# A change to a kernel

A Trainium2 kernel in raw Bass. Each change is traced through the code before it is run; then its result is given, and at the end why.

## The inputs

From the reference program:

~~~python
kernel_name = 'mk_seq_postln_d1_jaxref_r4_b7ea01'
_drawn_inputs = setup_inputs
def setup_inputs(seed: int=0):
    np.random.seed(seed)
    _w = jnp.asarray
    def _L0_attn_setup():
        import jax, jax.numpy as jnp
        import numpy as np
        key = jax.random.key(seed)
        k1, k2, k3 = jax.random.split(key, 3)
        B, S, D, N = (2, 512, 256, 16)
        H = D // N
        x = jax.random.normal(k1, (B, S, D), dtype=jnp.float32)
        W_qkv = jax.random.normal(k2, (N, D, 3 * H), dtype=jnp.float32) / np.sqrt(D).astype(np.float32)
        W_out = jax.random.normal(k3, (N, H, D), dtype=jnp.float32) / np.sqrt(D).astype(np.float32)
        return {'x': x, 'W_qkv': W_qkv, 'W_out': W_out}
    _L0_attn_in = _L0_attn_setup()
    def _L0_ffn_setup():
        import jax, jax.numpy as jnp
        import numpy as np
        B, S, D = (4, 512, 256)
        P = 9
        DM = D // 4
        EPS = 1e-05
        def _mix(x, mix_kernel):
            xp = jnp.pad(x, ((0, 0), (1, 1), (0, 0)))
            return mix_kernel[0] * xp[:, :-2] + mix_kernel[1] * xp[:, 1:-1] + mix_kernel[2] * xp[:, 2:]
        def _layernorm(h, gamma, beta):
            mu = jnp.mean(h, axis=-1, keepdims=True)
            var = jnp.var(h, axis=-1, keepdims=True)
            return (h - mu) * jax.lax.rsqrt(var + EPS) * gamma + beta
        key = jax.random.key(seed)
        ks = jax.random.split(key, 12)
        sc_in = 1.0 / np.sqrt(D)
        sc_mid = 1.0 / np.sqrt(DM)
        return {'x': jax.random.normal(ks[0], (B, S, D), dtype=jnp.float32), 'mix_kernel': jax.random.normal(ks[1], (3, D), dtype=jnp.float32) * 0.5, 'W1': jax.random.normal(ks[2], (P, D, DM), dtype=jnp.float32) * sc_in, 'b1': jnp.zeros((P, DM), dtype=jnp.float32), 'W2': jax.random.normal(ks[3], (P, DM, D), dtype=jnp.float32) * sc_mid, 'b2': jnp.zeros((P, D), dtype=jnp.float32), 'Wo1': jax.random.normal(ks[4], (D, DM), dtype=jnp.float32) * sc_in, 'bo1': jnp.zeros((DM,), dtype=jnp.float32), 'Wo2': jax.random.normal(ks[5], (DM, P), dtype=jnp.float32) * sc_mid, 'bo2': jnp.zeros((P,), dtype=jnp.float32), 'gamma': jnp.ones((D,), dtype=jnp.float32), 'beta': jnp.zeros((D,), dtype=jnp.float32)}
    _L0_ffn_in = _L0_ffn_setup()
    _d = {'L0_attn_x': _L0_attn_in['x'], 'L0_attn_W_qkv': _L0_attn_in['W_qkv'], 'L0_attn_W_out': _L0_attn_in['W_out'], 'L0_ffn_mix_kernel': _L0_ffn_in['mix_kernel'], 'L0_ffn_W1': _L0_ffn_in['W1'], 'L0_ffn_b1': _L0_ffn_in['b1'], 'L0_ffn_W2': _L0_ffn_in['W2'], 'L0_ffn_b2': _L0_ffn_in['b2'], 'L0_ffn_Wo1': _L0_ffn_in['Wo1'], 'L0_ffn_bo1': _L0_ffn_in['bo1'], 'L0_ffn_Wo2': _L0_ffn_in['Wo2'], 'L0_ffn_bo2': _L0_ffn_in['bo2'], 'L0_ffn_gamma': _L0_ffn_in['gamma'], 'L0_ffn_beta': _L0_ffn_in['beta']}
    _x0 = _d['L0_attn_x']
    _d['L0_attn_x'] = jax.random.normal(jax.random.fold_in(jax.random.key(seed), 1), (8, 1024, 256), dtype=_x0.dtype)
    del _x0
    return _d
def setup_inputs(seed=0):
    import zlib
    import numpy as np
    out = dict(_drawn_inputs(seed))
    spreads = {'L0_ffn_b1': (0.0, 0.1),
     'L0_ffn_b2': (0.0, 0.1),
     'L0_ffn_bo1': (0.0, 0.1),
     'L0_ffn_bo2': (0.0, 0.1),
     'L0_ffn_gamma': (1.0, 0.2),
     'L0_ffn_beta': (0.0, 0.1)}
    factors = {}
    for name, (base, spread) in spreads.items():
        noise = np.random.default_rng([zlib.crc32(name.encode()), seed]).standard_normal(out[name].shape)
        drawn = base * np.exp(spread * noise) if base else spread * noise
        out[name] = jnp.asarray(drawn.astype(out[name].dtype))
    for name, factor in factors.items():
        out[name] = (out[name] * factor).astype(out[name].dtype)
    return out
~~~

## The kernel

This version passes the check below. Parts that the changes do not touch are left out, as marked.

~~~python
from contextlib import ExitStack
import concourse.bass as bass
from concourse import mybir
ALU = mybir.AluOpType
ACT = mybir.ActivationFunctionType
AX_X = mybir.AxisListType.X
F32 = mybir.dt.float32
BF16 = mybir.dt.bfloat16
P = 128
BATCH, SEQ, D = 8, 1024, 256
HEADS, HD = 16, 16
KC = D // P
TILES = SEQ // P
CHUNK = 512
CHUNKS = SEQ // CHUNK
CT = CHUNK // P
QUAD = 4
QUADS = HEADS // QUAD
# ... lines 19 to 21 left out
TROWS = len(TERMS) * HD
# ... lines 23 to 27 left out
OW = 2 * HD
VBLOCKS = QUAD * VW // HD
VBLOCK = (0, 2, 3, 5)
RUNS = 64
SENDS = QUAD + 2
PATHS, DM = 9, 64
WEIGHT_DMAS = 16 * (4 + 3 * KC + 2 * ((PATHS + 1) * DM // P - 1) + 5)
PIECE = [(0, 1, 2), (3, 4, 5), (6, 7)]
def identity(eng, tile, done):
    eng.memset(tile[:, :], 0.0).then_inc(done, 1)
    eng.wait_ge(done, 1)
    eng.affine_select(out=tile[:, :], in_=tile[:, :], compare_op=ALU.not_equal, fill=1.0,
                      base=0, pattern=[[-1, P]], channel_multiplier=1).then_inc(done, 1)
# ... lines 41 to 45 left out
        for dst, first, part in ((qs, 0, pq), (ks, HEADS * HD, pk)):
# ... lines 47 to 54 left out
def project_stage(nc, x, w_qkv, wsum, wout, load_weights, w_loaded_all, qk_parts, v_rows, consts, quads):
    with ExitStack() as ctx:
        def sb(name, shape, dt):
            return ctx.enter_context(nc.sbuf_tensor(name, shape, dt))
        def pb(name, shape, dt):
            return ctx.enter_context(nc.psum_tensor(name, shape, dt))
        def sem(name):
            return ctx.enter_context(nc.semaphore(name))
# ... lines 63 to 88 left out
        xt_kept = sem("p_xt_kept")
# ... lines 90 to 98 left out
        with nc.Block() as block:
            @block.sync
            def _(sp):
# ... lines 102 to 108 left out
                def store(b, c):
                    u = b * CHUNKS + c
                    for m in range(QKM):
                        sp.wait_ge(lo_done, u * QKM + m + 1)
                        sp.dma_start(qk_parts[b, m * P:(m + 1) * P, :, c * CHUNK:(c + 1) * CHUNK],
                                     parts[:, c, m, :, :]).then_inc(parts_stored[c], 16)
                    sp.wait_ge(v_kept, 2 * u + 2)
                    sp.dma_start(v_rows[b].rearrange("t p v -> p t v")[:, c * CT:(c + 1) * CT, 0:D],
                                 v_sb[:, c, :, :])\
                        .then_inc(v_stored[c], 16)
# ... lines 119 to 142 left out
            def _(pool):
# ... lines 144 to 149 left out
                pool.affine_select(out=mask16[:, :, :], in_=mask16[:, :, :], compare_op=ALU.is_ge, fill=NEG,
                                   base=0, pattern=[[0, QUAD], [-1, P]], channel_multiplier=1).then_inc(const_done, 1)
# ... lines 152 to 192 left out
            def _(act):
                def keep_x(b, c):
                    act.wait_ge(xt_made, b * CHUNKS + c + 1)
                    act.activation(x_t[:, c, :, :], ps_t[:, :, :], ACT.Copy).then_inc(xt_kept, 1)
# ... lines 197 to 222 left out
                act.activation(wsum[:, :], ps_v[:, 0, 0, 0:P], ACT.Copy).then_inc(wsum_kept, 1)
            @block.tensor
            def _(pe):
                pe.wait_ge(ident_done, 2)
                pe.wait_ge(w_packed, 3 * KC)
                def transposes(b, c):
                    pe.wait_ge(x_loaded[c], 16 * b + 16)
                    pe.wait_ge(xt_kept, b * CHUNKS + c)
                    for k in range(KC):
                        for t in range(CT):
                            ins = pe.transpose(ps_t[:, k, t * P:(t + 1) * P],
                                               x_rows[:, c, t, k * P:(k + 1) * P], ident[:, :])
                    ins.then_inc(xt_made, 1)
                def turn(b, end):
                    for c in range(CHUNKS):
# ... lines 238 to 242 left out
                        pe.wait_ge(xt_kept, u + 1)
                        for m in range(QKM):
                            if not isinstance(u, int) or u:
                                pe.wait_ge(rest_done, (u - 1) * QKM + m + 1)
                            for k in range(KC):
                                last = pe.matmul(ps_qk[:, m, :], wqk[:, k, m, :], x_t[:, c, k, :],
                                                 start=(k == 0), stop=(k == KC - 1))
                            last.then_inc(qk_made, 1)
                        pe.wait_ge(v_kept, 2 * u)
                        for r in range(2):
                            for t in range(2):
                                for k in range(KC):
                                    s = (2 * r + t) * P
                                    last = pe.matmul(ps_v[:, r, t, :], x_t[:, c, k, s:s + P], wv[:, k, :],
                                                     start=(k == 0), stop=(k == KC - 1))
                            last.then_inc(v_made, 1)
# ... lines 259 to 272 left out
class Residual:
    def __init__(self, nc, ctx, inputs, load_in, heads_out):
        def sb(name, shape):
            return ctx.enter_context(nc.sbuf_tensor(name, shape, F32))
        def sem(name):
            return ctx.enter_context(nc.semaphore(name))
# ... lines 279 to 298 left out
        self.aw_stored = sem("a_aw_stored")
# ... lines 300 to 319 left out
    def invert(self, dve, b):
        dve.wait_ge(self.sums_loaded, 16 * (b + 1))
        dve.reciprocal(self.inv[:, 0, :], self.sums[:, :]).then_inc(self.inv_made, 1)
        dve.wait_ge(self.inv_made, b + 1)
        dve.tensor_tensor(self.inv[:, 1, :], self.inv[:, 0, :], self.wsum[:, :], ALU.mult)\
           .then_inc(self.inv_done, 1)
    def load_terms(self, sp, b):
        if not (isinstance(b, int) and b == 0):
            sp.wait_ge(self.aw_done, TILES * b)
            sp.sem_inc(self.carrier, 1)
        self.load_in(sp, b)
        sp.wait_ge(self.inv_done, b + 1)
        sp.dma_start(self.part_rows.rearrange("r (k q) -> (r k) q", q=P), self.inv[:, 1, :])\
            .then_inc(self.inv_stored, 16)
        sp.wait_ge(self.inv_stored, 16 * (b + 1))
        spread = self.part_rows.rearrange("(t r) (o d) -> r o t d", t=TILES, o=1)
        for r in range(P // HD):
            sp.dma_start(self.inv_in[r * HD:(r + 1) * HD, :, :],
                         spread[r].broadcast_to((HD, TILES, D))).then_inc(self.inv_loaded, 16)
    def add_tiles(self, pool, b, tiles):
        pool.wait_ge(self.in_loaded, 32 * (b + 1))
        pool.wait_ge(self.inv_loaded, 16 * (P // HD) * (b + 1))
        if tiles[0] == 0 and not (isinstance(b, int) and b == 0):
            pool.wait_ge(self.aw_stored, 16 * b)
        for i in tiles:
            pool.tensor_tensor(self.a_in[:, i, :], self.a_in[:, i, :], self.inv_in[:, i, :], ALU.mult)\
                .then_inc(self.scaled, 1)
        for i in tiles:
            pool.wait_ge(self.scaled, TILES * b + i + 1)
            pool.tensor_tensor(self.aw_sb[:, i, :], self.a_in[:, i, :], self.x_in[:, i, :], ALU.add)\
                .then_inc(self.aw_done, 1)
    def store_sum(self, sp, b):
        sp.wait_ge(self.aw_done, TILES * (b + 1))
        sp.sem_inc(self.carrier, 1)
        sp.dma_start(self.aw_rows[b].rearrange("(t p) d -> p t d", p=P), self.aw_sb[:, :, :])\
            .then_inc(self.aw_stored, 16)
def attend_stage(nc, qk_parts, v_rows, residual, consts, quads):
    with ExitStack() as ctx:
        def sb(name, shape, dt):
            return ctx.enter_context(nc.sbuf_tensor(name, shape, dt))
        def pb(name, shape, dt):
            return ctx.enter_context(nc.psum_tensor(name, shape, dt))
        def sem(name):
            return ctx.enter_context(nc.semaphore(name))
# ... lines 364 to 428 left out
        def part(share, g):
            n = len(share)
            at = sorted(([2, 4, 2, 4, 1, 4] + n * [4])[:n])
# ... lines 432 to 436 left out
        with nc.Block() as block:
            @block.sync
            def _(sp):
# ... lines 440 to 445 left out
                def turn(b, last):
                    for j in range(QUADS):
# ... lines 448 to 453 left out
                        if later or j:
                            before, jb = (b, j - 1) if j else (b - 1, QUADS - 1)
# ... lines 456 to 495 left out
            def _(act):
                def keep_o(t, e, c, gone):
# ... lines 498 to 501 left out
                    act.activation(o_sb[:, e, :, c * runs:(c + 1) * runs],
                                   ps_o[:, :].rearrange("p (i r) -> p r i", r=RUNS), ACT.Copy).then_inc(o_kept, 1)
# ... lines 504 to 507 left out
                def turn(b):
                    for j in range(QUADS):
                        t = QUADS * b + j
                        for st, (c, kt) in enumerate(STEPS):
# ... lines 512 to 514 left out
                            for h in range(QUAD):
                                n = QUAD * st + h
                                act.wait_ge(scores, QUAD * NST * t + n + 1)
                                act.activation(probs[:, st % PB, h, 0:width], ps_s[:, n % BANKS, 0:width],
                                               ACT.Exp, scale=SCALE).then_inc(exps[h % 2], 1)
# ... lines 520 to 528 left out
            def _(dve):
# ... lines 530 to 534 left out
                def split_max(v):
# ... lines 536 to 538 left out
                    dve.tensor_scalar(mrow[:, 0, :], src, -1.0, None, ALU.mult).then_inc(max_split, 1)
                    dve.wait_ge(max_split, 4 * v + 1)
                    dve.scalar_tensor_tensor(out=mrest[:, :], in0=src, scalar=-1.0, in1=mrow[:, 0, :],
                                             op0=ALU.mult, op1=ALU.subtract).then_inc(max_split, 1)
# ... lines 543 to 573 left out
            def _(pe):
                def rows(v, j, i):
                    heads, qt = UNITS[i]
                    first = isinstance(v, int) and v == 0
# ... lines 578 to 584 left out
                    for mask, products in banks(i):
                        for k, (out, h, s) in enumerate(products):
                            wide = out.shape[1]
                            last = pe.matmul(out, qs[0:TROWS, j, h, q], ks[0:TROWS, j, h, s:s + wide],
                                             start=k == 0, stop=mask is None)
                        if mask is not None:
                            n = mask.shape[1] if qt < 2 else 1
                            copies = mask16[:, 0:n, :] if qt < 2 else mask16[:, 0, :]
                            last = pe.matmul(mask, ident16[:, :], copies, start=False, stop=True)
                    last.then_inc(rows_made, 1)
# ... lines 595 to 601 left out
                def products(t, j, st):
# ... lines 603 to 610 left out
                    for h in range(QUAD):
                        last = pe.matmul(ps_o[h * OW:(h + 1) * OW, off:CHUNK], vblocks(vq)[:, j, kt, VBLOCK[h] * HD:(VBLOCK[h] + 2) * HD],
                                         probs[:, st % PB, h, 0:width],
                                         start=(kt == 0), stop=(kt == CT * (c + 1) - 1))
                    last.then_inc(pv_done, 1)
                def turn(b, last):
                    for j in range(QUADS):
# ... lines 618 to 620 left out
                        before = not (isinstance(t, int) and t == 0)
# ... lines 622 to 653 left out
def feed_stage(nc, residual, weights, w_loaded, out):
    with ExitStack() as ctx:
        def sb(name, shape, dt):
            return ctx.enter_context(nc.sbuf_tensor(name, shape, dt))
        def pb(name, shape, dt):
            return ctx.enter_context(nc.psum_tensor(name, shape, dt))
        def sem(name):
            return ctx.enter_context(nc.semaphore(name))
        w1_sb, w2_sb, wo2_sb, bias, mixk, row = weights
        PATHS, DM = w1_sb.shape[2] - 1, w1_sb.shape[3]
        MC = w2_sb.shape[1]
        LAST = MC - 1
# ... lines 666 to 677 left out
        x1_t = sb("f_x1_t", [P, KC, SEQ + 2], F32)
        xm = sb("f_xm", [P, 2, KC, SEQ], F32)
        mixa = sb("f_mixa", [P, KC, 2, SEQ], F32)
# ... lines 681 to 686 left out
        hid = sb("f_hid", [P, MC, CHUNK], F32)
        hm = sb("f_hm", [P, 2, MC, CHUNK], F32)
# ... lines 689 to 691 left out
        pick = sb("f_pick", [P, CT, PATHS], BF16)
        pick_t = sb("f_pick_t", [P, CHUNK], BF16)
        y = sb("f_y", [P, CT, D], F32)
        z = sb("f_z", [P, CT, D], F32)
        xb = sb("f_xb", [P, CT, D], F32)
        st_b = sb("f_st_b", [P, CT, 6], F32)
# ... lines 698 to 703 stand in the diff
        ps_k = pb("f_ps_k", [P, CHUNK], F32)
        ps_o = pb("f_ps_o", [P, 2, 2, D], F32)
        ps_c = pb("f_ps_c", [P, CHUNK], F32)
        ps_pick = ps_c[:, CHUNK // 2:CHUNK].bitcast(BF16)
        mask_banks = [ps_h[:, 0, :], ps_h[:, 1, :], ps_k[:, :], ps_h[:, 1, :], ps_k[:, :]]
        const_done = sem("f_const_done")
        pool_const = sem("f_pool_const")
        ones_done = sem("f_ones_done")
        bcast_made = sem("f_bcast_made")
        bcast_kept = sem("f_bcast_kept")
        aw_loaded = [sem(f"f_aw_loaded{e}") for e in range(2)]
# ... lines 715 to 720 stand in the diff
        mix0_done = sem("f_mix0_done")
        xm_done = sem("f_xm_done")
        chain = sem("f_chain")
        h_made = sem("f_h_made")
        h_kept = sem("f_h_kept")
# ... lines 726 to 730 left out
        hm_done = sem("f_hm_done")
        o_made = sem("f_o_made")
        y_done = sem("f_y_done")
        xb_done = sem("f_xb_done")
        carrier = sem("f_carrier")
# ... lines 736 to 747 stand in the diff
            for e in range(2):
                turn(BATCH - 2 + e, e, e == 1)
        with nc.Block() as block:
            @block.sync
            def _(sp):
                def store(b, c):
                    sp.wait_ge(res_done, CHUNKS * b + c + 1)
                    sp.dma_start(out[b].rearrange("(t p) d -> p t d", p=P)[:, c * CT:(c + 1) * CT, :],
                                 res[:, c, :, :]).then_inc(stored, 16)
                def turn(b, e, last):
                    if not isinstance(b, int) or b + 2 < BATCH:
# ... lines 759 to 766 stand in the diff
                sp.wait_ge(residual.aw_stored, 16 * (BATCH - 2))
                for b in range(2):
# ... lines 769 to 780 stand in the diff
                pool.memset(ones[:, :], 1.0).then_inc(ones_done, 1)
                identity(pool, ident, const_done)
                pool.memset(widen[:, :, :], 0.0).then_inc(pool_const, 1)
                pool.memset(half[:, :], -0.5).then_inc(pool_const, 1)
                pool.memset(pick_t[:, :], 0.0).then_inc(pool_const, 1)
                for k in range(KC):
                    pool.memset(x1_t[:, k, 0:SEQ + 2:SEQ + 1], 0.0).then_inc(pool_const, 1)
                for p in range(PATHS):
                    pool.memset(prio[:, p:p + 1], float(PATHS - p)).then_inc(pool_const, 1)
                pool.wait_ge(const_done, 2)
                pool.tensor_copy(ident16[:, :], ident[:, :]).then_inc(pool_const, 1)
                pool.wait_ge(pool_const, 4 + KC + PATHS)
# ... lines 793 to 800 stand in the diff
                def scale_a(before):
                    rsqrt(before + 1, ve_a[:, :], rs_a[:, :], TILES)
# ... lines 803 to 831 stand in the diff
                    act.wait_ge(bcast_made, i + 1)
                    act.activation(gb[:, i, :], ps_h[:, i, 0:D], ACT.Copy).then_inc(bcast_kept, 1)
# ... lines 834 to 843 stand in the diff
                    ins.then_inc(x1_done, 1)
                def keep_transposed(b, g):
                    act.wait_ge(xm_done, KC * b)
                    for k in range(KC):
# ... lines 848 to 889 stand in the diff
                links = [0]
                def link(ins, turn):
                    base, total = turn
                    links[0] += 1
                    ins.then_inc(chain, 1)
                    dve.wait_ge(chain, base + links[0])
                def statistics(src, tiles, st, mv, ve, at, nm=None):
                    for i in range(tiles):
                        ins = dve.bn_stats(st[:, i, :], src[:, i, :])
                    link(ins, at)
                    dve.sem_inc(carrier, 1)
                    for i in range(tiles):
                        ins = dve.bn_aggr(mv[:, i, :], st[:, i, :])
                    link(ins, at)
                    if nm is not None:
                        dve.tensor_scalar(nm, mv[:, :, 0], -1.0, None, ALU.mult)
                    dve.tensor_scalar(ve, mv[:, :, 1], EPS, None, ALU.add).then_inc(ve_done, 1)
                def layernorm(e, loads, at):
                    dve.wait_ge(aw_loaded[e], loads)
                    dve.sem_inc(carrier, 1)
                    statistics(aw[:, e, :, :], TILES, st_a, mv_a, ve_a[:, :], at, nm_a[:, :])
                def mix(b, e, k, at):
                    dve.wait_ge(mix0_done, KC * b + k + 1)
                    link(dve.scalar_tensor_tensor(out=mixa[:, k, 1, :], in0=x1_t[:, k, 1:SEQ + 1],
                                                  scalar=mixk[:, 1, k:k + 1], in1=mixa[:, k, 0, :],
                                                  op0=ALU.mult, op1=ALU.add), at)
                    dve.scalar_tensor_tensor(out=xm[:, e, k, :], in0=x1_t[:, k, 2:SEQ + 2],
                                             scalar=mixk[:, 2, k:k + 1], in1=mixa[:, k, 1, :],
                                             op0=ALU.mult, op1=ALU.add).then_inc(xm_done, 1)
                def choose(n, at):
                    dve.wait_ge(sc_made, n + 1)
                    link(dve.tensor_tensor(sc[:, :, :],
                                           ps_c[:, 0:CT * PATHS].rearrange("p (t q) -> p t q", q=PATHS),
                                           bo2_sb[:, :].rearrange("p (o q) -> p o q", o=1).broadcast_to((P, CT, PATHS)),
                                           ALU.add), at)
                    link(dve.tensor_reduce(best[:, 0, :], sc[:, :, :], AX_X, ALU.max), at)
                    link(dve.tensor_tensor(eq[:, :, :], sc[:, :, :],
                                           best[:, 0, :].rearrange("p (t o) -> p t o", o=1).broadcast_to((P, CT, PATHS)),
                                           ALU.is_equal), at)
                    link(dve.tensor_tensor(sc[:, :, :], eq[:, :, :],
                                           prio[:, :].rearrange("p (o q) -> p o q", o=1).broadcast_to((P, CT, PATHS)),
                                           ALU.mult), at)
                    link(dve.tensor_reduce(best[:, 1, :], sc[:, :, :], AX_X, ALU.max), at)
# ... lines 933 to 935 left out
                def keep_hidden(n, c, i):
                    rows = P if i < LAST else DM
                    dve.wait_ge(k_made, MC * n + i + 1)
                    dve.wait_ge(h_kept, (MC + 1) * (n + 1))
                    dve.tensor_tensor(hm[0:rows, c, i, :], mask_banks[i][0:rows, :], hid[0:rows, i, :], ALU.mult)\
                       .then_inc(hm_done, 1)
                def add_x1(n, e, c, r):
                    dve.wait_ge(o_made, 2 * n + r + 1)
# ... lines 944 to 957 stand in the diff
                        ins = dve.scalar_tensor_tensor(out=z[:, i, :], in0=z[:, i, :], scalar=rs_b[:, 0, i:i + 1],
# ... lines 959 to 1007 stand in the diff
                pe.wait_ge(ones_done, 1)
                for i in range(2):
                    pe.matmul(ps_h[:, i, 0:D], ones[0:1, :], row[:, i * D:(i + 1) * D], start=True, stop=True)\
                      .then_inc(bcast_made, 1)
                pe.matmul(ps_c[:, 0:PATHS], ones[0:1, :], row[:, 2 * D:2 * D + PATHS], start=True, stop=True)\
                  .then_inc(bcast_made, 1)
                pe.wait_ge(bcast_kept, 3)
                pe.wait_ge(pool_const, 5 + KC + PATHS)
                def transposes(b, e, g, k):
                    pe.wait_ge(x1_done, CHUNKS * b + g + 1)
                    pe.wait_ge(xt_kept, 4 * b + 2 * g)
                    for t in range(CT):
                        ins = pe.transpose(ps_t[:, k, t * P:(t + 1) * P],
                                           x1[:, e, g * CT + t, k * P:(k + 1) * P], ident[:, :])
                    ins.then_inc(xt_made, 1)
                def output(n, c, t):
                    if t % 2 == 0:
                        pe.wait_ge(y_done, 2 * n)
                    for m in range(MC):
                        rows = P if m < LAST else X2
                        ins = pe.matmul(ps_o[:, t // 2, t % 2, :], hm[0:rows, c, m, t * P:(t + 1) * P],
                                        w2_sb[0:rows, m, :], start=(m == 0), stop=(m == LAST))
                    if t % 2:
                        ins.then_inc(o_made, 1)
                def turn(b, e, last):
                    pe.wait_ge(xm_done, KC * (b + 1))
                    for c in range(CHUNKS):
                        n = CHUNKS * b + c
                        before = not (isinstance(n, int) and n == 0)
                        def hidden(i):
                            m = LAST if i == 0 else i - 1
                            if i >= 2:
                                pe.wait_ge(h_kept, (MC + 1) * n + i)
                            if i < 2 and before:
                                pe.wait_ge(hm_done, MC * (n - 1) + (1, 4)[i])
                            for k in range(KC):
                                ins = pe.matmul(ps_h[:, i % 2, :],
                                                w1_sb[:, k, 2 * m:2 * m + 2, :].rearrange("d p m -> d (p m)"),
                                                xm[:, e, k, c * CHUNK:(c + 1) * CHUNK],
                                                start=(k == 0), stop=(k == KC - 1))
                            ins.then_inc(h_made, 1)
                        hidden(0)
                        hidden(1)
                        pe.wait_ge(h_kept, (MC + 1) * n + 1)
                        for t in range(CT):
                            ins = pe.matmul(ps_c[:, t * PATHS:(t + 1) * PATHS], hid[DM:P, LAST, t * P:(t + 1) * P],
# ... lines 1054 to 1069 stand in the diff
                        ins.then_inc(pick_made, 1)
                        if before:
                            output(n - 1, 1 - c, 1)
                        pe.wait_ge(pick_kept, 2 * n + 1)
                        pe.wait_ge(h_kept, (MC + 1) * (n + 1))
                        for i in range(MC):
                            if i >= 3:
                                pe.wait_ge(hm_done, MC * n + i - 1)
                            pe.matmul(mask_banks[i], widen[:, 2 * i:2 * i + 2, :].rearrange("p q m -> p (q m)"),
                                      pick_t[:, :], start=True, stop=True).then_inc(k_made, 1)
                            if i in (2, 4) and before:
                                output(n - 1, 1 - c, 1 + i // 2)
                for g in range(CHUNKS):
                    for k in range(KC):
                        transposes(0, 0, g, k)
                turns(pe, turn)
                pe.wait_ge(hm_done, MC * CHUNKS * BATCH)
                pe.wait_ge(pick_kept, 2 * CHUNKS * BATCH)
                for t in range(CT):
                    output(CHUNKS * BATCH - 1, 1, t)
HANDED = {}
def project(nc, x, w_qkv, qk_parts, v_rows, consts, quads):
    HANDED.update(x=x, w_qkv=w_qkv)
# ... lines 1093 to 1096 left out
    HANDED.update(qk_parts=qk_parts, v_rows=v_rows, load_weights=load_weights)
def feed(nc, division, inputs, load_in, weights, w_loaded, out):
    w1_sb, w2_sb, wo2_sb, bias, mixk, wout_sb, row = weights
    x, w_qkv, qk_parts, v_rows, load_weights = \
        (HANDED[k] for k in ("x", "w_qkv", "qk_parts", "v_rows", "load_weights"))
    with ExitStack() as ctx:
        residual = Residual(nc, ctx, inputs, load_in, division.heads_out)
        with ExitStack() as inner:
            def sb(name, shape, dt):
                return inner.enter_context(nc.sbuf_tensor(name, shape, dt))
# ... lines 1107 to 1109 left out
            qs = sb("s_qs", [P, QUADS, QUAD, SEQ], BF16)
            ks = sb("s_ks", [P, QUADS, QUAD, SEQ], BF16)
# ... lines 1112 to 1114 left out
            project_stage(nc, x, w_qkv, residual.wsum, wout_sb, load_weights, w_loaded, qk_parts, v_rows, consts, quads)
            attend_stage(nc, qk_parts, v_rows, residual, consts, quads)
        feed_stage(nc, residual, (w1_sb, w2_sb, wo2_sb, bias, mixk, row), w_loaded, out)
# ... lines 1118 to 1120 left out
def layer(nc, x, w_qkv, w_out, mix_kernel, w1, b1, w2, b2, wo1, bo1, wo2, bo2, gamma, beta, out):
# ... lines 1122 to 1124 left out
    heads_out = nc.dram_tensor("heads_out", (BATCH, SEQ, D), F32).ap()
    PATHS, _, DM = w1.shape
    MC = (PATHS + 1) * DM // P
    LAST = MC - 1
    X2 = DM + PATHS
    with ExitStack() as ctx:
        def sb(name, shape, dt, stack=ctx):
            return stack.enter_context(nc.sbuf_tensor(name, shape, dt))
# ... lines 1133 to 1135 left out
        bias = sb("f_bias", [P, MC], F32)
        mixk = sb("f_mixk", [P, 3, KC], F32)
# ... lines 1138 to 1146 left out
        def load_weights(sp):
# ... lines 1148 to 1164 left out
            sp.dma_start(w2_sb[0:DM, LAST, :], w2[PATHS - 1]).then_inc(w_loaded, 16)
            sp.dma_start(w2_sb[DM:X2, LAST, :], b2).then_inc(w_loaded, 16)
            sp.dma_start(bias[0:DM, LAST:MC], b1[PATHS - 1].rearrange("(m o) -> m o", o=1)).then_inc(w_loaded, 16)
            sp.dma_start(bias[DM:P, LAST:MC], bo1.rearrange("(m o) -> m o", o=1)).then_inc(w_loaded, 16)
# ... lines 1169 to 1197 left out
~~~

## The check

Each version is built for the chip and then run in the instruction-level simulator with its race detector on. The run must end, and the outputs must be finite and agree with the reference within bounds. A version can fail by a data race, a semaphore race, a deadlock, NaN or inf, wrong values, a read of memory that it has not written, or a refusal by the build. The simulator fills memory that was never written with NaN and refuses most reads of bytes that still belong to an earlier tile.

## Change 1, to the kernel above

~~~diff
--- before.py
+++ after.py
@@ -698,6 +698,8 @@
         mv_b = sb("f_mv_b", [P, CT, 2], F32)
         ve_b = sb("f_ve_b", [P, CT], F32)
         rs_b = sb("f_rs_b", [P, 2, CT], F32)
+        nm_b = sb("f_nm_b", [P, CT], F32)
+        nb_b = sb("f_nb_b", [P, CT], F32)
         res = sb("f_res", [P, 2, CT, D], F32)
         ps_t = pb("f_ps_t", [P, 2, CHUNK], F32)
         ps_h = pb("f_ps_h", [P, 2, CHUNK], F32)
@@ -715,6 +717,7 @@
         ve_done = sem("f_ve_done")
         rs_done = sem("f_rs_done")
         nb_done = sem("f_nb_done")
+        nbb_done = sem("f_nbb_done")
         x1_done = sem("f_x1_done")
         xt_made = sem("f_xt_made")
         xt_kept = sem("f_xt_kept")
@@ -736,12 +739,13 @@
         res_done = sem("f_res_done")
         stored = sem("f_stored")
         def norms(b, c, last):
-            if isinstance(b, int) and b == 0:
-                return 2
-            return 5 * b + 2 * c - (1 if last else 0)
-        def turns(eng, turn):
+            return 5 * b - (0 if c and not last else 1 if c else 3)
+        TAIL = 1 + 5 * (BATCH - 1)
+        def turns(eng, turn, *between):
             for e in range(2):
                 turn(e, e, False)
+                if between:
+                    between[e]()
             with eng.Fori(1, BATCH // 2 - 1) as pair:
                 for e in range(2):
                     turn(2 * pair + e, e, False)
@@ -759,8 +763,8 @@
                         sp.wait_ge(x1_done, CHUNKS * (b + 1))
                         load_aw(b + 2, e)
                     if not (isinstance(b, int) and b == 0):
-                        store(b - 1, 1)
-                    store(b, 0)
+                        for c in range(CHUNKS):
+                            store(b - 1, c)
                 def load_aw(b, e):
                     sp.dma_start(aw[:, e, :, :], residual.aw_rows[b].rearrange("(t p) d -> p t d", p=P))\
                         .then_inc(aw_loaded[e], 16)
@@ -769,12 +773,15 @@
                     load_aw(b, b)
                 residual.send_out(sp, BATCH - 1, QUADS - 1)
                 residual.load_sums(sp, BATCH - 1)
-                residual.store_sum(sp, BATCH - 2)
-                residual.load_terms(sp, BATCH - 1)
-                residual.store_sum(sp, BATCH - 1)
-                sp.wait_ge(residual.aw_stored, 16 * BATCH)
-                turns(sp, turn)
-                store(BATCH - 1, 1)
+                def after_first():
+                    residual.store_sum(sp, BATCH - 2)
+                    residual.load_terms(sp, BATCH - 1)
+                def after_second():
+                    residual.store_sum(sp, BATCH - 1)
+                    sp.wait_ge(residual.aw_stored, 16 * BATCH)
+                turns(sp, turn, after_first, after_second)
+                for c in range(CHUNKS):
+                    store(BATCH - 1, c)
                 sp.wait_ge(stored, 16 * CHUNKS * BATCH)
             @block.gpsimd
             def _(pool):
@@ -793,8 +800,6 @@
                 pool.affine_select(out=widen[:, :, :], in_=widen[:, :, :], compare_op=ALU.not_equal, fill=1.0,
                                    base=0, pattern=[[-1, PATHS + 1], [0, DM]], channel_multiplier=1)\
                     .then_inc(pool_const, 1)
-                for p in PIECE[1:]:
-                    residual.add_tiles(pool, BATCH - 2, p)
                 def rsqrt(count, ve, rs, k):
                     pool.wait_ge(ve_done, count)
                     pool.tensor_tensor(rs, ve, half[:, 0:k], ALU.pow).then_inc(rs_done, 1)
@@ -803,29 +808,39 @@
                     pool.wait_ge(rs_done, before + 1)
                     pool.tensor_tensor(nb_a[:, :], nm_a[:, :], rs_a[:, :], ALU.mult).then_inc(nb_done, 1)
                 def add_beta(n, e, c):
-                    pool.wait_ge(res_done, n)
+                    pool.wait_ge(x1_done, n + 1)
                     pool.tensor_tensor(xb[:, :, :], x1[:, e, c * CT:(c + 1) * CT, :],
                                        gb[:, 1, :].rearrange("p (o d) -> p o d", o=1).broadcast_to((P, CT, D)),
                                        ALU.add).then_inc(xb_done, 1)
                 def finish(base):
                     for i in range(2):
                         rsqrt(base + i + 1, ve_b[:, :], rs_b[:, i, :], CT)
+                    pool.wait_ge(rs_done, base + 2)
+                    pool.tensor_tensor(nb_b[:, :], nm_b[:, :], rs_b[:, 1, :], ALU.mult).then_inc(nbb_done, 1)
                 def turn(b, e, last):
+                    first = isinstance(b, int) and b == 0
                     for c in range(CHUNKS):
-                        before = c or not (isinstance(b, int) and b == 0)
-                        if before:
-                            add_beta(CHUNKS * b + c - 1, *((e, 0) if c else (1 - e, 1)))
+                        n = CHUNKS * b + c
+                        if not first:
+                            finish(norms(b, c, last))
                         if c == 0 and not last:
-                            scale_a(norms(b, 0, last) - 1)
-                        if before:
-                            finish(norms(b, c, last))
+                            scale_a(1 if first else norms(b, c, last) + 2)
+                        if c:
+                            add_beta(n - 1, e, 0)
+                        elif not first:
+                            add_beta(n - 1, 1 - e, 1)
+                def after_first():
+                    for p in PIECE[1:]:
+                        residual.add_tiles(pool, BATCH - 2, p)
+                def after_second():
+                    for p in PIECE:
+                        residual.add_tiles(pool, BATCH - 1, p)
                 scale_a(0)
-                for p in PIECE:
-                    residual.add_tiles(pool, BATCH - 1, p)
                 pool.wait_ge(bcast_kept, 3)
-                turns(pool, turn)
+                turns(pool, turn, after_first, after_second)
+                finish(TAIL)
                 add_beta(CHUNKS * BATCH - 1, 1, 1)
-                finish(norms(BATCH, 0, True) - 1)
+                finish(TAIL + 2)
             @block.scalar
             def _(act):
                 for i in range(2):
@@ -834,10 +849,12 @@
                 act.wait_ge(bcast_made, 3)
                 act.activation(bo2_sb[:, :], ps_c[:, 0:PATHS], ACT.Copy).then_inc(bcast_kept, 1)
                 act.wait_ge(w_loaded, WEIGHT_DMAS)
-                def normalize(b, e, used, g):
+                def normalize(b, e, g):
                     act.wait_ge(nb_done, b + 1)
-                    act.wait_ge(xb_done, used)
-                    act.wait_ge(y_done, 2 * used)
+                    if not (isinstance(b, int) and b < 2):
+                        used = CHUNKS * (b - 2) + g + 1
+                        act.wait_ge(xb_done, used)
+                        act.wait_ge(y_done, 2 * used)
                     for i in range(g * CT, (g + 1) * CT):
                         ins = act.activation(x1[:, e, i, :], aw[:, e, i, :], ACT.Identity, scale=rs_a[:, i:i + 1],
                                              bias=nb_a[:, i:i + 1])
@@ -848,42 +865,62 @@
                         act.wait_ge(xt_made, 4 * b + 2 * g + k + 1)
                         act.activation(x1_t[:, k, 1 + g * CHUNK:1 + (g + 1) * CHUNK], ps_t[:, k, :],
                                        ACT.Copy).then_inc(xt_kept, 1)
-                def mix_first(b):
-                    act.wait_ge(xt_kept, 4 * (b + 1))
-                    for k in range(KC):
-                        act.activation(mixa[:, k, 0, :], x1_t[:, k, 0:SEQ], ACT.Copy,
-                                       scale=mixk[:, 0, k:k + 1]).then_inc(mix0_done, 1)
+                def mix_first(b, k):
+                    act.wait_ge(xt_kept, 4 * b + KC + k + 1)
+                    act.activation(mixa[:, k, 0, :], x1_t[:, k, 0:SEQ], ACT.Copy,
+                                   scale=mixk[:, 0, k:k + 1]).then_inc(mix0_done, 1)
+                def end(n, c):
+                    act.wait_ge(nbb_done, n + 1)
+                    if not (isinstance(n, int) and n == 0):
+                        act.wait_ge(stored, 16 * n)
+                    for i in range(CT):
+                        ins = act.activation(res[:, c, i, :], z[:, i, :], ACT.Identity, scale=rs_b[:, 1, i:i + 1],
+                                             bias=nb_b[:, i:i + 1])
+                    ins.then_inc(res_done, 1)
                 def turn(b, e, last):
                     for c in range(CHUNKS):
                         n = CHUNKS * b + c
+                        ahead = c == 1 and not last
+                        def keep_hidden(m):
+                            act.wait_ge(h_made, MC * n + m + 2)
+                            act.activation(hid[:, m, :], ps_h[:, (m + 1) % 2, :], ACT.Identity,
+                                           bias=bias[:, m:m + 1]).then_inc(h_kept, 1)
                         act.wait_ge(hm_done, MC * n)
                         act.wait_ge(h_made, MC * n + 1)
                         act.activation(hid[DM:P, LAST, :], ps_h[DM:P, 0, :], ACT.Tanh,
                                        bias=bias[DM:P, LAST:MC]).then_inc(h_kept, 1)
                         act.activation(hid[0:DM, LAST, :], ps_h[0:DM, 0, :], ACT.Identity,
                                        bias=bias[0:DM, LAST:MC]).then_inc(h_kept, 1)
-                        for m in range(LAST):
-                            act.wait_ge(h_made, MC * n + m + 2)
-                            act.activation(hid[:, m, :], ps_h[:, (m + 1) % 2, :], ACT.Identity,
-                                           bias=bias[:, m:m + 1]).then_inc(h_kept, 1)
-                            if m < CHUNKS and c == 1 and not last:
-                                normalize(b + 1, 1 - e, CHUNKS * b, m)
-                        if c == 1 and not last:
-                            for g in range(CHUNKS):
-                                keep_transposed(b + 1, g)
+                        keep_hidden(0)
+                        if ahead:
+                            normalize(b + 1, 1 - e, 1)
+                            keep_transposed(b + 1, 0)
+                        keep_hidden(1)
+                        keep_hidden(2)
+                        if ahead:
+                            keep_transposed(b + 1, 1)
+                            mix_first(b + 1, 0)
+                        keep_hidden(3)
+                        if ahead:
+                            mix_first(b + 1, 1)
                         act.wait_ge(pick_made, n + 1)
                         act.activation(pick_t[0:PATHS, :], ps_pick[0:PATHS, :], ACT.Copy).then_inc(pick_kept, 1)
                         if not (isinstance(n, int) and n < 2):
                             act.wait_ge(o_made, 2 * (n - 1))
                         act.activation(hm[DM:X2, c, LAST, :], ps_pick[0:PATHS, :], ACT.Copy).then_inc(pick_kept, 1)
-                        if c == 1 and not last:
-                            mix_first(b + 1)
+                        if not (isinstance(b, int) and b == 0):
+                            end(n - 2, c)
+                        if c == 0 and not last:
+                            normalize(b + 1, 1 - e, 0)
                 for g in range(CHUNKS):
-                    normalize(0, 0, 0, g)
+                    normalize(0, 0, g)
                 for g in range(CHUNKS):
                     keep_transposed(0, g)
-                mix_first(0)
+                for k in range(KC):
+                    mix_first(0, k)
                 turns(act, turn)
+                for c in range(CHUNKS):
+                    end(CHUNKS * (BATCH - 1) + c, c)
             @block.vector
             def _(dve):
                 dve.wait_ge(w_loaded, WEIGHT_DMAS)
@@ -944,14 +981,17 @@
                     dve.tensor_tensor(y[:, 2 * r:2 * r + 2, :], ps_o[:, r, :, :],
                                       x1[:, e, c * CT + 2 * r:c * CT + 2 * r + 2, :], ALU.add)\
                        .then_inc(y_done, 1)
-                def finish(n, c, base, store_count, at):
+                def finish(n, base, at):
                     dve.wait_ge(y_done, 2 * n + 2)
                     dve.sem_inc(carrier, 1)
                     statistics(y, CT, st_b, mv_b, ve_b[:, :], at)
+                    if not (isinstance(n, int) and n == 0):
+                        dve.wait_ge(res_done, n)
                     for i in range(CT):
                         ins = dve.scalar_tensor_tensor(out=z[:, i, :], in0=y[:, i, :], scalar=mv_b[:, i, 0:1],
                                                        in1=gb[:, 0, :], op0=ALU.subtract, op1=ALU.mult)
                     link(ins, at)
+                def finish_rest(n, base, at):
                     dve.wait_ge(rs_done, base + 1)
                     dve.wait_ge(xb_done, n + 1)
                     for i in range(CT):
@@ -959,49 +999,49 @@
                                                        in1=xb[:, i, :], op0=ALU.mult, op1=ALU.add)
                     link(ins, at)
                     dve.sem_inc(carrier, 1)
-                    statistics(z, CT, st_b, mv_b, ve_b[:, :], at)
-                    dve.wait_ge(stored, store_count)
-                    dve.wait_ge(rs_done, base + 2)
-                    for i in range(CT):
-                        ins = dve.tensor_scalar(res[:, c, i, :], z[:, i, :], mv_b[:, i, 0:1],
-                                                rs_b[:, 1, i:i + 1], ALU.subtract, ALU.mult)
-                    ins.then_inc(res_done, 1)
+                    statistics(z, CT, st_b, mv_b, ve_b[:, :], at, nm_b[:, :])
                 def turn(b, e, last):
                     first = isinstance(b, int) and b == 0
-                    at = (A0 + (TOTAL * b - FINISH if not first else 0), None)
+                    at = (A0 + (0 if first else TOTAL * b - 2 * FINISH), None)
                     links[0] = 0
                     for c in range(CHUNKS):
                         n = CHUNKS * b + c
-                        before = not (first and c == 0)
-                        eb, cb = (e, 0) if c else (1 - e, 1)
+                        if not first:
+                            finish(n - 2, norms(b, c, last), at)
                         choose(n, at)
+                        if not first:
+                            finish_rest(n - 2, norms(b, c, last), at)
                         if c == 0 and not last:
                             layernorm(1 - e, 8 * (b + e) + 16, at)
-                        if before:
-                            add_x1(n - 1, eb, cb, 0)
+                        if c == 1 and not last:
+                            for k in range(KC):
+                                mix(b + 1, 1 - e, k, at)
+                        if n_before := c or not first:
+                            add_x1(n - 1, *((e, 0) if c else (1 - e, 1)), 0)
                         for i in range(MC):
                             keep_hidden(n, c, i)
-                            if i == 2 and c == 1 and not last:
-                                for k in range(KC):
-                                    mix(b + 1, 1 - e, k, at)
-                        if before:
-                            add_x1(n - 1, eb, cb, 1)
-                        if before:
-                            finish(n - 1, cb, norms(b, c, last), 16 * CHUNKS * (b if c else b - 1), at)
-                    assert last or links[0] == TOTAL - (FINISH if first else 0), links
+                        if n_before:
+                            add_x1(n - 1, *((e, 0) if c else (1 - e, 1)), 1)
+                    assert links[0] == TOTAL - (2 * FINISH if first else 2 + KC if last else 0), links
+                def after_first():
+                    residual.invert(dve, BATCH - 1)
                 FINISH = 2 + 2 + 2
                 A0, TOTAL = 2 + KC, 2 * 5 + 2 + KC + 2 * FINISH
-                residual.invert(dve, BATCH - 1)
                 layernorm(0, 16, (0, None))
                 dve.wait_ge(bcast_kept, 3)
                 for k in range(KC):
                     mix(0, 0, k, (0, None))
                 assert links[0] == A0, links
-                turns(dve, turn)
+                turns(dve, turn, after_first, lambda: None)
+                at = (A0 + TOTAL * BATCH - 2 * FINISH - 2 - KC, None)
+                links[0] = 0
+                n = CHUNKS * (BATCH - 1)
+                finish(n, TAIL, at)
+                finish_rest(n, TAIL, at)
                 for r in range(2):
-                    add_x1(CHUNKS * BATCH - 1, 1, 1, r)
-                finish(CHUNKS * BATCH - 1, 1, norms(BATCH, 0, True) - 1, 16 * CHUNKS * (BATCH - 1),
-                       (A0 + TOTAL * (BATCH - 1) - FINISH, None))
+                    add_x1(n + 1, 1, 1, r)
+                finish(n + 1, TAIL + 2, at)
+                finish_rest(n + 1, TAIL + 2, at)
             @block.tensor
             def _(pe):
                 pe.wait_ge(w_loaded, WEIGHT_DMAS)
@@ -1054,16 +1094,13 @@
                                             wo2_sb[DM:P, :], start=True, stop=True)
                         ins.then_inc(sc_made, 1)
                         for i in range(2, MC):
+                            if c == 1 and not last and i in (2, 4):
+                                for k in range(KC):
+                                    transposes(b + 1, 1 - e, i // 2 - 1, k)
                             hidden(i)
-                        before = not (isinstance(n, int) and n == 0)
                         if before:
                             pe.wait_ge(pick_kept, 2 * n)
-                        for g in range(CHUNKS):
-                            if c == 1 and not last:
-                                for k in range(KC):
-                                    transposes(b + 1, 1 - e, g, k)
-                            if g == 0 and before:
-                                output(n - 1, 1 - c, 0)
+                            output(n - 1, 1 - c, 0)
                         pe.wait_ge(picked, n + 1)
                         for t in range(CT):
                             ins = pe.transpose(ps_pick[0:PATHS, t * P:(t + 1) * P], pick[:, t, :], ident16[:, :])
~~~

### Trace

1. Hunks in order.
 - SBUF: adds `nm_b`, `nb_b` ([P, CT] F32, 16 bytes a partition each); adds semaphore `nbb_done`.
 - `norms`, `TAIL`: new `ve_done`/`rs_done` bases. `turns` gains callbacks after turns 0 and 1.
 - SP: both stores of batch b-1 are issued in turn b; the last residual work moves into callbacks.
 - Pool: `add_beta` waits on `x1_done`, no longer `res_done`; `finish` also forms `nb_b`; order inside a turn changes.
 - ACT: `normalize` split, `mix_first` per k, new `end` writes `res` from `z`, `rs_b`, `nb_b`.
 - DVE: `finish` split in two, two chunks late; the write of `res` and its waits on `stored` and `rs_done` base+2 go; `mix` moves forward.
 - PE: transposes interleave with `hidden`; `output(..., 0)` moves.

2. Do the counts agree? `ve_done` gets 1 from the first layernorm and 1 in turn 0, so turn 1 starts at 2. `norms(1,0)` = 5-3 = 2. Its c=0 adds two for the finish and one for the layernorm, giving 5; `norms(1,1)` = 5. Middle, b=4: 1+1+15 = 17 = 20-3. Last, b=7: 1+1+30 = 32 = 35-3; c=1 without a layernorm is 34 = 35-1. The tail starts at 36 = `TAIL`. `scale_a(1 if first else norms+2)` waits for 2, then 5. The counts fit.

3. `chain`: choose has 5 links, layernorm 2, mixes KC=2, a finish 2+1+1+2 = 6 = `FINISH`. Turn 0 has 10+2+2 = 14 = TOTAL-12; a middle turn 26 = TOTAL; the last 22 = TOTAL-(2+KC). Bases A0+26b-12 and the tail base A0+26*8-12-4 match. The asserts hold.

4. Do the callbacks deadlock? SP runs turn 0 (x1_done 2, `load_aw(2)`), then `store_sum(6)` needs Pool's `PIECE[1:]` tiles, which Pool issues after its own turn 0. Pool's turn 0 needs only ve_done 2 and x1_done 1. `load_terms(7)` needs inv_done 8 from DVE's `after_first`. SP turn 1 stores batch 0, needing `end(0)` and `end(1)` in ACT turn 1. Pool's `after_second` then needs loads already issued and aw_stored 16*7. No cycle appears.

5. Is `res` reused safely? `end(n, c)` waits `stored` 16n, so every earlier store has landed, and SP's next store waits for the next `res_done`. One store is in flight at a time, so the full count is unambiguous.

6. `xb`: can `add_beta(n-1)` overwrite it while DVE reads it for n-2? Pool first runs `finish(norms(...))`, whose second `rsqrt` waits ve_done base+2. DVE makes that increment after the linked z operation that reads `xb`. In the tail `finish(TAIL)` precedes `add_beta(15)`. Closed.

7. `x1` refill: `normalize(2,·,g)` waits xb_done g+1 and y_done 2(g+1), exactly the readers of batch 0 group g. For g=0 in turn 1 both come from turn 0's c=1; for g=1 they come from turn 1's c=0, issued before ACT's c=1. `rs_a` and `nb_a` are rewritten only after a layernorm that follows choose(2b), which needs xm from both normalized groups. Closed.

8. `z`, `nm_b`, `nb_b`, `rs_b[:,1]`: ACT's `end` reads z, rs_b and nb_b. DVE rewrites z after `dve.wait_ge(res_done, n)`, and the second statistics, writing `nm_b`, come later still. Pool rewrites `rs_b[:,1]` and `nb_b` only after that ve_done. Those four are ordered, and first writes precede first reads.

9. `ve_b`: who protects it? Pool's second `rsqrt(base + 2, ve_b, rs_b[:, 1, :])` reads `ve_b` after ve_done base+2. The removed DVE code had `dve.wait_ge(rs_done, base + 2)` before finishing, so that read was over before the next write. The new `finish_rest` ends with `statistics(z, ...)` and no such wait. The next write of `ve_b` is in the next `finish`: `dve.wait_ge(y_done, 2 * n + 2)`, then `statistics(y, ..., ve_b)`. The new `dve.wait_ge(res_done, n)` stands after this write.

10. Does another path close it? Turn 1, c=0 (n=2): DVE `finish_rest(0)` raises ve_done to 4; Pool's read of `ve_b` waits for 4. DVE then waits on aw_loaded (layernorm), o_made, k_made, h_kept and its own y_done. Chunk 3 opens with `finish(1)`, which rewrites `ve_b` on y_done 4.
 - o_made 4 and k_made come from PE. PE waits on pick_kept up to 5, h_kept, hm_done, picked, y_done, none of them after Pool's read.
 - ACT waits nbb_done 1 only in `end(0, 0)`, issued after both pick_kept increments of chunk 2, so pick_kept 5 and h_kept do not cover it. `normalize(2,·,0)` with its nb_done wait is later still.
 - The aw_loaded DMA for batch 2 depends on x1_done 2, older than the read.
 - `rs_done` is next awaited in `finish_rest(1)`, after the write.
 Lines 933-935 of `choose` are left out; they precede `finish_rest` here, before ve_done 4 is raised, so they cannot cover this read.

11. Does the layernorm in between help? It only signals Pool through ve_done; DVE awaits nothing back before `finish(1)`. The c=1 to next-turn gap is alike: mix0_done rests on nb_done from the earlier `scale_a`. In the tail `finish(15)` waits y_done 32, also without rs_done 38. The Trainium skill's architecture page says engines run independently and order only through semaphores, so Pool's read and DVE's write of `ve_b` are unordered.

12. PE order: transposes(b+1, 0) at i=2 wait on x1_done from ACT after `keep_hidden(0)`, which needs hidden(1), already issued. At i=4 they wait xt_kept 4(b+1)+2 from `keep_transposed(b+1, 0)`, placed before `keep_hidden(1)`. `mix_first` waits 4b+KC+k+1, its own preceding copies. These close.

13. Weighing: counts, callbacks and the other buffers hold. The lost rs_done base+2 wait leaves a write-after-read on `ve_b` unordered from turn 1 onward. Values probably survive, since Pool's read is short and much DVE work lies between, but the race detector should report the missing order. The forecast is a data race on `ve_b`.

Verdict before the run: it fails with a data race (chance of passing: 12 in 100).

### Result

The version failed with a data race.

~~~text
RaceCondition: Single-core race (core 0)
WRITE(f_ve_b) without proper synchronization with prior op READ(f_ve_b) which is Pool instruction #476, but this WRITE is only synchronized with Pool instructions through #475.
Prior Instruction I-8723 :  PL TensorTensor wait:S[f_ve_done]>=4 out=[dt.float32@f_rs_b_set+4:[[8, 128], [1, 4]]] in=[dt.float32@f_ve_b_set:[[4, 128], [1, 4]], dt.float32@f_half_set:[[8, 128], [1, 4]]] op=AluOpType.pow  update:S[f_rs_done]++1
Current Instruction I-9702 : DVE TensorScalarPtr wait:S[f_chain]>=33 out=[dt.float32@f_ve_b_set:[[4, 128], [1, 4]]] in=[dt.float32@f_mv_b_set+1:[[8, 128], [2, 4]], 0.00001] op0=AluOpType.add reverse0=False op1=AluOpType.bypass reverse1=False apply_transpose=False is_tensor_scalar_addr=False is_scalar_tensor_tensor=False is_tensor_tensor_scan=False negate_second_output=False  update:S[f_ve_done]++1
~~~

## Trying a fix

Steps 9 and 10 found this: Pool's `ve_b` read behind `ve_done` 4 belongs to `finish(2)`; DVE's write behind `chain` 33 (18 + 15 links) is `finish(1)`. `finish` must wait for `rs_done` at its own `base`, which counts every earlier Pool read, including the tail.

~~~diff
--- before.py
+++ after.py
@@ -983,4 +983,5 @@
                        .then_inc(y_done, 1)
                 def finish(n, base, at):
+                    dve.wait_ge(rs_done, base)
                     dve.wait_ge(y_done, 2 * n + 2)
                     dve.sem_inc(carrier, 1)
~~~

At `finish(1)` the base is 5, so the wait covers both reads of the preceding finish and the later `scale_a`; the tail waits for 36 and 38. Pool reaches each count before its next `add_beta`, from `ve_done` increments DVE has already issued, so no cycle appears. No memory or count changes. The remaining risk is a second fault behind the first, in the reordered stages or a left-out line; the traced orders make that less likely. Chance of passing: 84 in 100.

The patched version passed the check.

The run confirms that a DVE wait for Pool's earlier `ve_b` reads removes the race and starts no deadlock; the patched version was not run on a chip. The patch cures the fault. It asks slightly more than needed: for `finish(1)`, `rs_done` 4 covers the read, while 5 also takes in `scale_a`. The wait precedes all the statistics, so DVE gives up running those beside these Pool operations.

## Why change 1 failed

The rule that decides the case, that a rewrite must be ordered after the other engine's read, comes from the message; the Trainium skill's architecture page calls unsynchronised access across engines a real hazard. Before the change, `dve.wait_ge(rs_done, base + 2)`, placed before the write of `res`, protected `ve_b` as well. A chip has no order here either and could be harmed, though the long DVE work between makes a wrong value unlikely (not run).

The trace in hindsight. The forecast was right. Step 9 decided it by asking what replaced the removed `rs_done` wait, and step 10 followed the other paths to exactly the pair in the message.

Step 12 has a slip: "transposes(b+1, 0) at i=2 wait on x1_done from ACT after `keep_hidden(0)`". Group 0's count comes from `normalize(b + 1, 1 - e, 0)` at the end of the c=0 trip; only group 1 is normalized after `keep_hidden(0)`. The absence of a deadlock there is unaffected. Step 7 also says too much with "exactly the readers of batch 0 group g": PE's `transposes` read `x1` as well. They are covered, because `y_done` follows `o_made`, which PE raises on matmuls issued after those transposes.

Step 10 mentions left-out lines but places them before `ve_done` 4, so nothing rests on them. The result settles the doubt whether another wait covered the read. The patched version supports steps 2 to 8: it keeps their lines and adds one wait.

To carry over. When a change drops a wait, as here by moving the use of a result to another engine, list every buffer that the wait protected, here the input `ve_b` as well as the result, and check that some remaining wait or chain of waits still orders the first rewrite of each after the other engine's read.
